# A change to a kernel

A Trainium2 kernel in raw Bass. Each change is traced through the code before it is run; then its result is given, and at the end why.

## The inputs

From the reference program:

~~~python
kernel_name = 'mk_adaln_ffn_d1_seqx_r2_3c370b'
_drawn_inputs = setup_inputs
def setup_inputs(seed: int=0):
    np.random.seed(seed)
    _w = jnp.asarray
    def _rec_inputs():
        import jax
        import jax.numpy as jnp
        _rk = jax.random.key(seed)
        x = -0.0003929 + 0.9999 * jax.random.normal(jax.random.fold_in(_rk, 1), (128, 128, 512), jnp.float32)
        _lenS = 128 - jax.random.randint(jax.random.fold_in(_rk, 7), (128,), 0, max(1, 128 // 4) + 1, jnp.int32)
        _lenS2 = 128 - jax.random.randint(jax.random.fold_in(_rk, 8), (128,), 0, max(1, 128 // 4) + 1, jnp.int32)
        itok_B_0_63 = jax.random.randint(jax.random.fold_in(_rk, 11), (128,), 0, 64, jnp.int32)
        return (x, itok_B_0_63)
    x, itok_B_0_63 = _rec_inputs()
    def _L0_cond_setup():
        import jax, jax.numpy as jnp
        import numpy as np
        NUM_CATEGORIES = 64
        INPUT_DIM = 512
        HIDDEN_DIM = 512
        B = 128
        S = 64
        key = jax.random.key(seed)
        kx, kc, kw = jax.random.split(key, 3)
        x = jax.random.normal(kx, (B, S, INPUT_DIM), dtype=jnp.float32)
        cat_ids = jax.random.randint(kc, (B,), 0, NUM_CATEGORIES, dtype=jnp.int32)
        W = 0.02 * jax.random.normal(kw, (NUM_CATEGORIES, INPUT_DIM, HIDDEN_DIM), dtype=jnp.float32)
        b = jnp.zeros((NUM_CATEGORIES, HIDDEN_DIM), dtype=jnp.float32)
        return {'x': x, 'cat_ids': cat_ids, 'W': W, 'b': b}
    _L0_cond_all = _L0_cond_setup()
    _L0_cond_in = {k: v for k, v in _L0_cond_all.items() if k in ('W', 'b')}
    del _L0_cond_all
    def _L0_ffn_setup():
        import jax, jax.numpy as jnp
        import numpy as np
        EPS = 1e-08
        key = jax.random.key(seed)
        kx, kw = jax.random.split(key)
        x = jax.random.normal(kx, (8, 2048, 512), dtype=jnp.float32)
        weight = jax.random.normal(kw, (512, 512), dtype=jnp.float32) * (1.0 / np.sqrt(512))
        return {'x': x, 'weight': weight}
    _L0_ffn_all = _L0_ffn_setup()
    _L0_ffn_in = {k: v for k, v in _L0_ffn_all.items() if k in ('weight',)}
    del _L0_ffn_all
    return {'x': x, 'itok_B_0_63': itok_B_0_63, 'L0_cond_W': _L0_cond_in['W'], 'L0_cond_b': _L0_cond_in['b'], 'L0_ffn_weight': _L0_ffn_in['weight']}
def setup_inputs(seed=0):
    import zlib
    import numpy as np
    out = dict(_drawn_inputs(seed))
    spreads = {'L0_cond_b': (0.0, 0.1)}
    factors = {}
    for name, (base, spread) in spreads.items():
        noise = np.random.default_rng([zlib.crc32(name.encode()), seed]).standard_normal(out[name].shape)
        drawn = base * np.exp(spread * noise) if base else spread * noise
        out[name] = jnp.asarray(drawn.astype(out[name].dtype))
    for name, factor in factors.items():
        out[name] = (out[name] * factor).astype(out[name].dtype)
    return out
~~~

## The kernel

This version passes the check below.

~~~python
import concourse.bass as bass
from concourse import mybir
from contextlib import ExitStack
F32 = mybir.dt.float32
F32R = mybir.dt.float32r
BF16 = mybir.dt.bfloat16
I32 = mybir.dt.int32
I16 = mybir.dt.int16
ALU = mybir.AluOpType
ACT = mybir.ActivationFunctionType
AX = mybir.AxisListType
P = 128
EPS = 1e-8
LEVELS = 127.0
HALF_OFFSET = 2.0**14
ROUNDER = 1.5 * 2.0**23 + HALF_OFFSET
NEW, W_OFFSET, BIAS_OFFSET, CATEGORY, COLUMNS = 0, 1, 2, 3, 4
def adaln_ffn(nc, xx, itok, cond_w, cond_b, ffn_t, out):
    B, S, D = out.shape
    C, _, W_FREE = cond_w.shape
    H = cond_b.shape[1]
    O = ffn_t.shape[1] // (H // P)
    KD, KH = D // P, H // P
    assert B == P and S == P and O == D and W_FREE == KD * H
    U = 8
    W_RING, BIAS_RING, XT_RING, Q_RING, STAT_RING = 4, 8, 4, 4, 4
    COND_BANKS, PS_RING = 4, 2
    LO_AHEAD, HI_AHEAD, W_AHEAD, XX_AHEAD = 3, 4, 6, 4
    X_AHEAD, SEED_AHEAD, Y_BEHIND, STORE_BEHIND = 2, 2, 2, 3
    PIECES = 2
    PIECE = W_FREE // PIECES
    BUSY = 12
    ctx = ExitStack()
    with ctx:
        def sb(name, shape, dt=F32):
            return ctx.enter_context(nc.sbuf_tensor("sb_" + name, shape, dt))
        def sem(name):
            return ctx.enter_context(nc.semaphore(name))
        w_raw = sb("w_raw", [P, W_RING * W_FREE])
        w_hi = sb("w_hi", [P, W_RING * W_FREE], F32R)
        w_lo = sb("w_lo", [P, W_RING * W_FREE], F32R)
        bias = sb("bias", [P, BIAS_RING * H])
        x_both = sb("x_both", [P, U, 2 * D])
        xT_hi = sb("xT_hi", [P, XT_RING, D], F32R)
        xT_lo = sb("xT_lo", [P, XT_RING, D], F32R)
        a_rounded = sb("a_rounded", [P, Q_RING, H])
        aT = sb("aT", [P, Q_RING, H], BF16)
        absmax = sb("absmax", [P, STAT_RING])
        a_step = sb("a_step", [P, STAT_RING])
        a_inv = sb("a_inv", [P, STAT_RING])
        y_scale = sb("y_scale", [P, STAT_RING])
        ident = sb("ident", [P, P])
        ident_bf = sb("ident_bf", [P, P], BF16)
        ones = sb("ones", [P, P])
        zeros = sb("zeros", [P, H], BF16)
        rounder = sb("rounder", [P, 1])
        free_index = sb("free_index", [P, P])
        part_index = sb("part_index", [P, 1])
        cat_row_i = sb("cat_row_i", [P, B], I32)
        cat_col_i = sb("cat_col_i", [P, 1], I32)
        cat_row = sb("cat_row", [P, B])
        cat_col = sb("cat_col", [P, 1])
        key_row = sb("key_row", [P, B])
        key_col = sb("key_col", [P, 1])
        key_below = sb("key_below", [P, B])
        cat_below = sb("cat_below", [P, B])
        first_ids = sb("first_ids", [1, 3], I32)
        n_below = sb("n_below", [P, 1])
        rank = sb("rank", [P, 1])
        is_first = sb("is_first", [P, 1], BF16)
        later_cat = sb("later_cat", [P, B], BF16)
        place = sb("place", [P, B], BF16)
        cat_col_bf = sb("cat_col_bf", [P, 1], BF16)
        part_index_bf = sb("part_index_bf", [P, 1], BF16)
        n_cats_below = sb("n_cats_below", [P, 1], I32)
        slots = sb("slots", [P, 2], I32)
        w_offset_col = sb("w_offset_col", [P, 1], BF16)
        bias_offset_col = sb("bias_offset_col", [P, 1], BF16)
        table = sb("table", [1, B, COLUMNS], I32)
        element_table = sb("element_table", [1, B], I32)
        ffn_raw = sb("ffn_raw", [P, KH * O])
        ffn_abs = sb("ffn_abs", [P, KH * O], BF16)
        ffn_sum = sb("ffn_sum", [P, 1])
        w_scale = sb("w_scale", [P, 1])
        w_step = sb("w_step", [P, 1])
        half_up = sb("half_up", [P, 1])
        half_down = sb("half_down", [P, 1])
        ffn_minus = sb("ffn_minus", [P, KH * O], BF16)
        ffnT = sb("ffnT", [P, KH, O], BF16)
        marks = sb("marks", [P, 1])
        def ps(name, dt=F32, n=512):
            return ctx.enter_context(nc.psum_tensor("ps_" + name, [P, n], dt))
        cond_ps = [ps(f"cond{n}") for n in range(COND_BANKS)]
        y_ps = [ps(f"y{n}") for n in range(PS_RING)]
        aT_ps = [ps(f"aT{n}", BF16, 1024) for n in range(PS_RING)]
        cat_row_loaded = sem("cat_row_loaded")
        cat_col_loaded = sem("cat_col_loaded")
        ffn_loaded = sem("ffn_loaded")
        xT0_loaded = sem("xT0_loaded")
        w0_loaded = [sem(f"w0_loaded{k}") for k in range(KD)]
        bias0_loaded = sem("bias0_loaded")
        x_loaded = [sem(f"x_loaded{n}") for n in range(U)]
        w_loaded = [sem(f"w_loaded{n}") for n in range(U)]
        stored = [sem(f"stored{n}") for n in range(U)]
        consts_done = sem("consts_done")
        start_dve = sem("start_dve")
        first_there = sem("first_there")
        placed = sem("placed")
        offsets_there = sem("offsets_there")
        ffn_summed = sem("ffn_summed")
        ffn_sum_mm_done = sem("ffn_sum_mm_done")
        ffn_scaled = sem("ffn_scaled")
        ffn_minus_done = sem("ffn_minus_done")
        ffn_ternary = sem("ffn_ternary")
        table_done = sem("table_done")
        elements_done = sem("elements_done")
        counts_mm_done = sem("counts_mm_done")
        elements_mm_done = sem("elements_mm_done")
        table_mm_done = sem("table_mm_done")
        banks_opened = sem("banks_opened")
        w0_hi_done = sem("w0_hi_done")
        w0_lo_done = sem("w0_lo_done")
        x_taken = sem("x_taken")
        absmax_taken = sem("absmax_taken")
        x_hi_done = sem("x_hi_done")
        x_lo_done = sem("x_lo_done")
        w_hi_done = sem("w_hi_done")
        w_lo_done = sem("w_lo_done")
        bias_seeded = sem("bias_seeded")
        cond_mm_done = sem("cond_mm_done")
        absmax_done = sem("absmax_done")
        a_step_done = sem("a_step_done")
        a_inv_done = sem("a_inv_done")
        y_scale_done = sem("y_scale_done")
        a_rounded_done = sem("a_rounded_done")
        aT_done = sem("aT_done")
        aT_moved = sem("aT_moved")
        y_mm_done = sem("y_mm_done")
        y_done = sem("y_done")
        block = ctx.enter_context(nc.Block())
        def row_of(eng, step, first, n):
            _, values = nc.values_load_multi_w_load_instructions(
                table[0:1, bass.ds(step, 1), first:first + n].rearrange("a s c -> a (s c)"),
                engines=[eng.engine], skip_runtime_bounds_check_because=
                "the table's entries are clamped or ranks among 128 when it is computed")
            return values
        def bounded(eng, value, most):
            return nc.s_assert_within(value, 0, most, skip_runtime_bounds_check_because=
                                      "the table's entries are clamped categories, ranks and slots")
        def element_of(eng, step):
            _, (element,) = nc.values_load_multi_w_load_instructions(
                element_table[0:1, bass.ds(step, 1)], engines=[eng.engine],
                skip_runtime_bounds_check_because="the elements of the table are ranks among 128")
            return bounded(eng, element, B - 1)
        def w_slot(eng, step):
            new, offset = row_of(eng, step, NEW, 2)
            return bounded(eng, new, 1), bounded(eng, offset, (W_RING - 1) * W_FREE)
        def over_steps(eng, body):
            for u in range(U):
                body(0, u, True, False)
            with eng.Fori(1, B // U - 1) as group:
                r0 = eng.snap(group * U)
                for u in range(U):
                    body(r0, u, False, False)
            for u in range(U):
                body(B - U, u, False, True)
        def x_landed(step, n):
            return (step - n) * (16 // U) + 16
        def w_landed(step, n):
            return (step - n) * (32 // U) + (0 if n == 0 else 32)
        @block.sync
        def _(sp):
            sp.dma_start(cat_row_i[:, :], itok.rearrange("(a b) -> a b", a=1).to_broadcast([P, B])).then_inc(cat_row_loaded, 16)
            sp.dma_start(cat_col_i[:, :], itok.rearrange("(p a) -> p a", a=1)).then_inc(cat_col_loaded, 16)
            sp.dma_start(ffn_raw[:, :], ffn_t[:, :]).then_inc(ffn_loaded, 16)
            def store(step, n):
                element = element_of(sp, step)
                sp.wait_ge(y_done, step + 1)
                sp.dma_start(out[bass.ds(element, 1), :, :].rearrange("a s o -> (a s) o"),
                             x_both[:, n, 0:O]).then_inc(stored[n], 16)
            def load_x(element, n):
                sp.dma_start(x_both[:, n, :],
                             xx[bass.ds(element, 1), :, :].rearrange("a s d -> (a s) d")).then_inc(x_loaded[n], 16)
            def load_w(step, n, freed):
                new, w_offset, bias_offset, category = row_of(sp, step, NEW, 4)
                new = bounded(sp, new, 1)
                w_offset = bounded(sp, w_offset, (W_RING - 1) * W_FREE)
                bias_offset = bounded(sp, bias_offset, (BIAS_RING - 1) * H)
                category = bounded(sp, category, C - 1)
                with sp.If(new > 0):
                    if freed is not None:
                        sp.wait_ge(w_lo_done, freed)
                    sp.dma_start(w_raw[:, bass.ds(w_offset, W_FREE)],
                                 cond_w[bass.ds(category, 1), :, :].rearrange("c p f -> (c p) f"),
                                 ).then_inc(w_loaded[n], 16)
                    sp.dma_start(bias[:, bass.ds(bias_offset, H)],
                                 cond_b[bass.ds(category, 1), :].to_broadcast([P, H])).then_inc(w_loaded[n], 16)
                with sp.Else():
                    sp.sem_inc(w_loaded[n], 32)
            sp.wait_ge(first_there, 1)
            _, (category, _, element) = nc.values_load_multi_w_load_instructions(
                first_ids[0:1, 0:3], engines=[sp.engine], skip_runtime_bounds_check_because=
                "a clamped category, and an element among 128")
            element = bounded(sp, element, B - 1)
            category = bounded(sp, category, C - 1)
            sp.dma_start(x_both[:, 0, D:2 * D],
                         xx[bass.ds(element, 1), :, D:2 * D].rearrange("a s d -> (a s) d")).then_inc(xT0_loaded, 16)
            for k in range(KD):
                sp.dma_start(w_raw[:, k * H:(k + 1) * H],
                             cond_w[bass.ds(category, 1), :, k * H:(k + 1) * H].rearrange("c p f -> (c p) f"),
                             ).then_inc(w0_loaded[k], 16)
                if k == 0:
                    sp.dma_start(bias[:, 0:H], cond_b[bass.ds(category, 1), :].to_broadcast([P, H])
                                 ).then_inc(bias0_loaded, 16)
            sp.dma_start(x_both[:, 0, 0:D],
                         xx[bass.ds(element, 1), :, 0:D].rearrange("a s d -> (a s) d")).then_inc(x_loaded[0], 16)
            sp.wait_ge(elements_done, 1)
            load_x(element_of(sp, 1), 1)
            sp.wait_ge(table_done, 1)
            for step in range(1, W_RING):
                load_w(step, step, None)
                if step + 1 < XX_AHEAD:
                    load_x(element_of(sp, step + 1), step + 1)
            for step in range(W_RING, W_AHEAD):
                if step == W_RING:
                    sp.wait_ge(w0_lo_done, KD)
                load_w(step, step, None if step == W_RING else PIECES * (step - W_RING))
            def body(r0, u, first, last):
                r = r0 + u
                if not first or u >= STORE_BEHIND:
                    store(r - STORE_BEHIND, (u - STORE_BEHIND) % U)
                if not last or u + XX_AHEAD < U:
                    n = (u + XX_AHEAD) % U
                    element = element_of(sp, r + XX_AHEAD)
                    if not first or u + XX_AHEAD >= U:
                        sp.wait_ge(stored[n], (r + XX_AHEAD - U - n) * (16 // U) + 16)
                    load_x(element, n)
                if not last or u + W_AHEAD < U:
                    load_w(r + W_AHEAD, (u + W_AHEAD) % U, (r + W_AHEAD - W_RING) * PIECES)
            over_steps(sp, body)
            for u in range(U - STORE_BEHIND, U):
                store(B - U + u, u)
            for n in range(U):
                sp.wait_ge(stored[n], 16 * (B // U))
        @block.gpsimd
        def _(pool):
            pool.memset(ident[:, :], 1.0).then_inc(consts_done, 1)
            pool.memset(ones[:, :], 1.0).then_inc(consts_done, 1)
            pool.memset(rounder[:, :], ROUNDER).then_inc(consts_done, 1)
            pool.iota(free_index[:, :], [[1, P]], base=0, channel_multiplier=0,
                      allow_small_or_imprecise_dtypes=True).then_inc(consts_done, 1)
            pool.iota(part_index[:, :], [[1, 1]], base=0, channel_multiplier=1,
                      allow_small_or_imprecise_dtypes=True).then_inc(consts_done, 1)
            pool.memset(zeros[:, :], 0.0).then_inc(consts_done, 1)
            pool.wait_ge(consts_done, 6)
            pool.affine_select(out=ident[:, :], in_=ident[:, :], compare_op=ALU.is_equal, fill=0.0,
                               base=0, pattern=[[-1, P]], channel_multiplier=1).then_inc(consts_done, 1)
            def split_x(step, n):
                if n == 0 and type(step) is int and step == 0:
                    pool.wait_ge(xT0_loaded, 16)
                else:
                    pool.wait_ge(x_loaded[n], x_landed(step, n))
                    pool.sem_inc(x_taken, 1)
                m = n % XT_RING
                pool.tensor_copy(xT_hi[:, m, :], x_both[:, n, D:2 * D]).then_inc(x_hi_done, 1)
                pool.wait_ge(x_hi_done, step + 1)
                pool.tensor_tensor(xT_lo[:, m, :], x_both[:, n, D:2 * D], xT_hi[:, m, :].bitcast(F32),
                                   ALU.subtract).then_inc(x_lo_done, 1)
            for step in range(X_AHEAD):
                split_x(step, step)
            def body(r0, u, first, last):
                r = r0 + u
                if not last or u + X_AHEAD < U:
                    if not first or u + X_AHEAD >= XT_RING:
                        pool.wait_ge(cond_mm_done, r + X_AHEAD - XT_RING + 1)
                    split_x(r + X_AHEAD, (u + X_AHEAD) % U)
                s = u % STAT_RING
                if first and u == 0:
                    pool.wait_ge(ffn_scaled, 1)
                pool.wait_ge(absmax_done, r + 1)
                pool.sem_inc(absmax_taken, 1)
                pool.tensor_scalar(y_scale[:, s:s + 1], absmax[:, s:s + 1], EPS, w_step[:, 0:1],
                                   ALU.add, ALU.mult).then_inc(y_scale_done, 1)
            over_steps(pool, body)
        @block.scalar
        def _(act):
            def bias_slot(step):
                (bias_offset,) = row_of(act, step, BIAS_OFFSET, 1)
                return bounded(act, bias_offset, (BIAS_RING - 1) * H)
            def seed(bias_offset, n):
                act.activation(cond_ps[n % COND_BANKS][:, :], bias[:, bass.ds(bias_offset, H)],
                               ACT.Copy).then_inc(bias_seeded, 1)
            def split_high(new, offset, step, n):
                with act.If(new > 0):
                    act.wait_ge(w_loaded[n], w_landed(step, n))
                    for piece in range(PIECES):
                        at = offset + piece * PIECE
                        act.activation(w_hi[:, bass.ds(at, PIECE)], w_raw[:, bass.ds(at, PIECE)],
                                       ACT.Copy).then_inc(w_hi_done, 1)
                with act.Else():
                    if type(step) is not int or step > 1:
                        act.wait_ge(w_hi_done, (step - 1) * PIECES)
                    act.sem_inc(w_hi_done, PIECES)
            act.wait_ge(consts_done, 3)
            act.activation(marks[:, 0:1], rounder[:, :], ACT.Abs)
            act.wait_ge(elements_mm_done, 1)
            act.activation(element_table[:, :], y_ps[1][0:1, 0:B], ACT.Copy).then_inc(elements_done, 1)
            act.wait_ge(ffn_loaded, 16)
            act.activation(ffn_abs[:, :], ffn_raw[:, :], ACT.Abs,
                           accum_out=ffn_sum[:, 0:1]).then_inc(ffn_summed, 1)
            for k in range(KD):
                act.wait_ge(w0_loaded[k], 16)
                act.activation(w_hi[:, k * H:(k + 1) * H], w_raw[:, k * H:(k + 1) * H],
                               ACT.Copy).then_inc(w0_hi_done, 1)
                if k == 0:
                    act.wait_ge(banks_opened, COND_BANKS)
                    act.wait_ge(bias0_loaded, 16)
                    seed(0, 0)
            act.wait_ge(table_done, 1)
            for step in range(1, HI_AHEAD):
                new, offset = w_slot(act, step)
                if step < SEED_AHEAD:
                    bias_offset = bias_slot(step)
                split_high(new, offset, step, step)
                if step < SEED_AHEAD:
                    act.wait_ge(w_loaded[step], 32)
                    seed(bias_offset, step)
            def move(step, n, first):
                act.wait_ge(aT_done, step + 1)
                if not first or n >= Q_RING:
                    act.wait_ge(y_mm_done, step - Q_RING + 1)
                act.activation(aT[:, n % Q_RING, :], aT_ps[n % PS_RING][:, 0:H].bitcast(I16), ACT.Copy,
                               bias=-HALF_OFFSET).then_inc(aT_moved, 1)
            def body(r0, u, first, last):
                r = r0 + u
                if not first or u:
                    move(r - 1, (u - 1) % U, first)
                if not first or u >= Q_RING:
                    act.wait_ge(aT_done, r - Q_RING + 1)
                act.wait_ge(a_inv_done, r + 1)
                act.activation(a_rounded[:, u % Q_RING, :], cond_ps[u % COND_BANKS][:, :], ACT.Identity,
                               bias=rounder[:, 0:1], scale=a_inv[:, u % STAT_RING:u % STAT_RING + 1]).then_inc(a_rounded_done, 1)
                if last and u == U - 1:
                    move(r, u, False)
                if not last or u + SEED_AHEAD < U:
                    bias_offset = bias_slot(r + SEED_AHEAD)
                    n = (u + SEED_AHEAD) % U
                    act.wait_ge(w_loaded[n], w_landed(r + SEED_AHEAD, n))
                    seed(bias_offset, n)
                if not last or u + HI_AHEAD < U:
                    new, offset = w_slot(act, r + HI_AHEAD)
                    split_high(new, offset, r + HI_AHEAD, (u + HI_AHEAD) % U)
            over_steps(act, body)
        @block.vector
        def _(dve):
            begun = [0]
            def begin(instruction):
                begun[0] += 1
                instruction.then_inc(start_dve, 1)
            def done():
                dve.wait_ge(start_dve, begun[0])
            dve.wait_ge(cat_row_loaded, 16)
            begin(dve.tensor_scalar(cat_row[:, :], cat_row_i[:, :], 0.0, float(C - 1), ALU.max, ALU.min))
            dve.wait_ge(consts_done, 7)
            done()
            begin(dve.scalar_tensor_tensor(key_row[:, :], cat_row[:, :], float(B), free_index[:, :], ALU.mult, ALU.add))
            begin(dve.tensor_reduce(first_ids[0:1, 0:1], cat_row[0:1, :], AX.X, ALU.min))
            done()
            begin(dve.tensor_reduce(first_ids[0:1, 1:2], key_row[0:1, :], AX.X, ALU.min))
            done()
            dve.tensor_scalar(first_ids[0:1, 2:3], first_ids[0:1, 1:2], B - 1, None, ALU.bitwise_and).then_inc(first_there, 1)
            dve.wait_ge(cat_col_loaded, 16)
            begin(dve.tensor_scalar(cat_col[:, :], cat_col_i[:, :], 0.0, float(C - 1), ALU.max, ALU.min))
            done()
            begin(dve.scalar_tensor_tensor(key_col[:, :], cat_col[:, :], float(B), part_index[:, :], ALU.mult, ALU.add))
            begin(dve.tensor_scalar(cat_below[:, :], cat_row[:, :], cat_col[:, 0:1], None, ALU.is_lt))
            begin(dve.tensor_scalar(later_cat[:, :], cat_row[:, :], cat_col[:, 0:1], None, ALU.is_gt))
            done()
            begin(dve.tensor_copy(cat_col_bf[:, :], cat_col[:, :]))
            begin(dve.tensor_copy(part_index_bf[:, :], part_index[:, :]))
            begin(dve.tensor_scalar(key_below[:, :], key_row[:, :], key_col[:, 0:1], None, ALU.is_lt))
            begin(dve.tensor_reduce(n_below[:, :], cat_below[:, :], AX.X, ALU.add))
            done()
            begin(dve.tensor_reduce(rank[:, :], key_below[:, :], AX.X, ALU.add))
            done()
            begin(dve.tensor_tensor(is_first[:, :], rank[:, :], n_below[:, :], ALU.is_equal))
            begin(dve.tensor_scalar(place[:, :], free_index[:, :], rank[:, 0:1], None, ALU.is_equal))
            done()
            dve.sem_inc(placed, 1)
            dve.wait_ge(counts_mm_done, 1)
            begin(dve.tensor_copy(n_cats_below[:, :], y_ps[0][:, 0:1]))
            done()
            begin(dve.tensor_scalar(slots[:, 0:1], n_cats_below[:, :], W_RING - 1, None, ALU.bitwise_and))
            begin(dve.tensor_scalar(slots[:, 1:2], n_cats_below[:, :], BIAS_RING - 1, None, ALU.bitwise_and))
            done()
            begin(dve.tensor_scalar(w_offset_col[:, :], slots[:, 0:1], float(W_FREE), None, ALU.mult))
            begin(dve.tensor_scalar(bias_offset_col[:, :], slots[:, 1:2], float(H), None, ALU.mult))
            begin(dve.tensor_copy(ident_bf[:, :], ident[:, :]))
            done()
            dve.sem_inc(offsets_there, 1)
            dve.wait_ge(table_mm_done, 1)
            dve.tensor_copy(table[:, :, :].rearrange("a b c -> a (b c)"), cond_ps[COND_BANKS - 1][0:1, :]).then_inc(table_done, 1)
            for k in range(KD):
                dve.wait_ge(w0_hi_done, k + 1)
                dve.tensor_tensor(w_lo[:, k * H:(k + 1) * H], w_raw[:, k * H:(k + 1) * H],
                                  w_hi[:, k * H:(k + 1) * H].bitcast(F32), ALU.subtract).then_inc(w0_lo_done, 1)
            def split_low(new, offset, step):
                with dve.If(new > 0):
                    for piece in range(PIECES):
                        at = offset + piece * PIECE
                        dve.wait_ge(w_hi_done, (step - 1) * PIECES + piece + 1)
                        dve.tensor_tensor(w_lo[:, bass.ds(at, PIECE)], w_raw[:, bass.ds(at, PIECE)],
                                          w_hi[:, bass.ds(at, PIECE)].bitcast(F32), ALU.subtract).then_inc(w_lo_done, 1)
                with dve.Else():
                    if type(step) is not int or step > 1:
                        dve.wait_ge(w_lo_done, (step - 1) * PIECES)
                    dve.sem_inc(w_lo_done, PIECES)
            dve.wait_ge(table_done, 1)
            for step in range(1, LO_AHEAD):
                new, offset = w_slot(dve, step)
                split_low(new, offset, step)
            def ternary_begin():
                dve.wait_ge(ffn_sum_mm_done, 1)
                begin(dve.tensor_scalar(w_scale[:, :], y_ps[0][:, 8:9], 1.0 / (O * H), EPS, ALU.mult, ALU.add))
                done()
                begin(dve.tensor_scalar(half_up[:, :], w_scale[:, :], 0.5, None, ALU.mult))
                begin(dve.tensor_scalar(half_down[:, :], w_scale[:, :], -0.5, None, ALU.mult))
                dve.tensor_scalar(w_step[:, :], w_scale[:, :], 1.0 / LEVELS, None, ALU.mult).then_inc(ffn_scaled, 1)
                done()
                dve.tensor_scalar(ffn_minus[:, :], ffn_raw[:, :], half_down[:, 0:1], None,
                                  ALU.is_lt).then_inc(ffn_minus_done, 1)
            def ternary_end():
                dve.wait_ge(ffn_minus_done, 1)
                dve.scalar_tensor_tensor(ffnT[:, :, :].rearrange("p k o -> p (k o)"), ffn_raw[:, :], half_up[:, 0:1],
                                         ffn_minus[:, :], ALU.is_gt, ALU.subtract).then_inc(ffn_ternary, 1)
            def result(step, n):
                s = n % STAT_RING
                dve.wait_ge(y_mm_done, step + 1)
                dve.wait_ge(y_scale_done, step + 1)
                dve.scalar_tensor_tensor(x_both[:, n, 0:O], y_ps[n % PS_RING][:, :], y_scale[:, s:s + 1],
                                         x_both[:, n, 0:D], ALU.mult, ALU.add).then_inc(y_done, 1)
            def body(r0, u, first, last):
                r = r0 + u
                s = u % STAT_RING
                dve.wait_ge(cond_mm_done, r + 1)
                dve.tensor_reduce(absmax[:, s:s + 1], cond_ps[u % COND_BANKS][:, :], AX.X, ALU.max,
                                  apply_absolute_value=True).then_inc(absmax_done, 1)
                dve.wait_ge(absmax_done, r + 1)
                dve.tensor_scalar(a_step[:, s:s + 1], absmax[:, s:s + 1], EPS, 1.0 / LEVELS,
                                  ALU.add, ALU.mult).then_inc(a_step_done, 1)
                dve.wait_ge(a_step_done, r + 1)
                dve.reciprocal(a_inv[:, s:s + 1], a_step[:, s:s + 1]).then_inc(a_inv_done, 1)
                if first and u == 0:
                    ternary_begin()
                elif first and u == 1:
                    ternary_end()
                else:
                    if first and u == Y_BEHIND:
                        dve.wait_ge(x_loaded[0], 16)
                    result(r - Y_BEHIND, (u - Y_BEHIND) % U)
                if not last or u + LO_AHEAD < U:
                    new, offset = w_slot(dve, r + LO_AHEAD)
                    split_low(new, offset, r + LO_AHEAD)
            over_steps(dve, body)
            for u in range(U - Y_BEHIND, U):
                result(B - U + u, u)
        @block.tensor
        def _(pe):
            def open_bank(n):
                pe.matmul(cond_ps[n][:, :], zeros[:, 0:P], zeros[:, :], start=True, stop=True,
                          skip_group_check=True).then_inc(banks_opened, 1)
            pe.wait_ge(consts_done, 6)
            for n in range(COND_BANKS - 1):
                open_bank(n)
            pe.wait_ge(placed, 1)
            pe.matmul(y_ps[0][:, 0:1], later_cat[:, :], is_first[:, :], start=True, stop=True).then_inc(counts_mm_done, 1)
            pe.matmul(y_ps[1][0:1, 0:B], part_index_bf[:, 0:1], place[:, :], start=True, stop=True).then_inc(elements_mm_done, 1)
            table_ps = cond_ps[COND_BANKS - 1][0:1, :].rearrange("a (b c) -> a b c", c=COLUMNS)
            pe.matmul(table_ps[:, :, NEW], is_first[:, 0:1], place[:, :], start=True, stop=False, skip_group_check=True)
            pe.matmul(table_ps[:, :, CATEGORY], cat_col_bf[:, 0:1], place[:, :], start=False, stop=False, skip_group_check=True)
            pe.wait_ge(offsets_there, 1)
            pe.matmul(table_ps[:, :, W_OFFSET], w_offset_col[:, 0:1], place[:, :], start=False, stop=False, skip_group_check=True)
            pe.matmul(table_ps[:, :, BIAS_OFFSET], bias_offset_col[:, 0:1], place[:, :], start=False, stop=True,
                      skip_group_check=True).then_inc(table_mm_done, 1)
            def keep_busy(n):
                for _ in range(n):
                    pe.matmul(y_ps[1][:, :], zeros[:, 0:P], zeros[:, :], start=True, stop=True)
            pe.wait_ge(elements_done, 1)
            keep_busy(BUSY // 2)
            pe.wait_ge(table_done, 1)
            open_bank(COND_BANKS - 1)
            pe.wait_ge(ffn_summed, 1)
            pe.matmul(y_ps[0][:, 8:9], ones[:, :], ffn_sum[:, :], start=True, stop=True).then_inc(ffn_sum_mm_done, 1)
            keep_busy(BUSY - BUSY // 2)
            def second_product(step, n, first):
                pe.wait_ge(aT_moved, step + 1)
                if first and n == 0:
                    pe.wait_ge(ffn_ternary, 1)
                if not first or n >= PS_RING:
                    pe.wait_ge(y_done, step - PS_RING + 1)
                for k in range(KH):
                    last_mm = pe.matmul(y_ps[n % PS_RING][:, :], aT[:, n % Q_RING, k * P:(k + 1) * P],
                                        ffnT[:, k, :], start=(k == 0), stop=(k == KH - 1))
                last_mm.then_inc(y_mm_done, 1)
            def a_transpose(step, n, first):
                pe.wait_ge(a_rounded_done, step + 1)
                if not first or n >= PS_RING:
                    pe.wait_ge(aT_moved, step - PS_RING + 1)
                low = a_rounded[:, n % Q_RING, :].bitcast(BF16).rearrange("p (h two) -> p h two", two=2)
                for k in range(KH):
                    last_t = pe.transpose(aT_ps[n % PS_RING][:, k * P:(k + 1) * P],
                                          low[:, k * P:(k + 1) * P, 0], ident_bf[:, :])
                last_t.then_inc(aT_done, 1)
            def body(r0, u, first, last):
                r = r0 + u
                _, offset = w_slot(pe, r)
                start = first and u == 0
                pe.wait_ge(x_lo_done, r + 1)
                pe.wait_ge(bias_seeded, r + 1)
                n = u % XT_RING
                for k in range(KD):
                    if start:
                        pe.wait_ge(w0_lo_done, k + 1)
                    elif k * PIECES % KD == 0:
                        pe.wait_ge(w_lo_done, (r - 1) * PIECES + k * PIECES // KD + 1)
                    x_hi_k = xT_hi[:, n, k * P:(k + 1) * P]
                    x_lo_k = xT_lo[:, n, k * P:(k + 1) * P]
                    w_hi_k = w_hi[:, bass.ds(offset + k * H, H)]
                    w_lo_k = w_lo[:, bass.ds(offset + k * H, H)]
                    ps_cond = cond_ps[u % COND_BANKS][:, :]
                    pe.matmul(ps_cond, x_hi_k, w_hi_k, start=False, stop=False, skip_group_check=True)
                    pe.matmul(ps_cond, x_hi_k, w_lo_k, start=False, stop=False, skip_group_check=True)
                    last_mm = pe.matmul(ps_cond, x_lo_k, w_hi_k, start=False, stop=(k == KD - 1), skip_group_check=True)
                last_mm.then_inc(cond_mm_done, 1)
                if not first or u >= 1:
                    a_transpose(r - 1, (u - 1) % U, first)
                if not first or u >= Y_BEHIND:
                    second_product(r - Y_BEHIND, (u - Y_BEHIND) % U, first)
                if last and u == U - 1:
                    second_product(r - 1, u - 1, False)
                    a_transpose(r, u, False)
                    second_product(r, u, False)
            over_steps(pe, body)
def kernel(x, itok_B_0_63, L0_cond_W, L0_cond_b, L0_ffn_weight):
    import numpy as np
    import concourse.bacc as bacc
    from concourse.bass_utils import run_bass_kernel_spmd
    nc = bacc.Bacc("TRN2", target_bir_lowering=False, num_devices=1)
    x, w, ffn = np.asarray(x), np.asarray(L0_cond_W), np.asarray(L0_ffn_weight)
    B, S, D = x.shape
    C, _, H = w.shape
    O = ffn.shape[0]
    x_t = x.reshape(B, S, D // P, P).transpose(0, 3, 2, 1).reshape(B, P, D // P * S)
    w_rows = w.reshape(C, D // P, P, H).transpose(0, 2, 1, 3).reshape(C, P, D // P * H)
    ffn_rows = ffn.T.reshape(H // P, P, O).transpose(1, 0, 2).reshape(P, H // P * O)
    arrays, args = {}, []
    given = {"xx": np.concatenate([x, x_t], axis=2), "itok": itok_B_0_63, "cond_w": w_rows, "cond_b": L0_cond_b, "ffn_t": ffn_rows}
    for name, a in given.items():
        a = np.ascontiguousarray(a)
        arrays[name] = a
        args.append(nc.dram_tensor(name, a.shape, mybir.dt.from_np(a.dtype), kind="ExternalInput").ap())
    out = nc.dram_tensor("out", x.shape, mybir.dt.float32, kind="ExternalOutput").ap()
    adaln_ffn(nc, *args, out)
    return run_bass_kernel_spmd(nc, [arrays], core_ids=[0]).results[0]["out"]
~~~

## The check

Each version is built for the chip and then run in the instruction-level simulator with its race detector on. The run must end, and the outputs must be finite and agree with the reference within bounds. A version can fail by a data race, a semaphore race, a deadlock, NaN or inf, wrong values, a read of memory that it has not written, or a refusal by the build. The simulator fills memory that was never written with NaN and refuses most reads of bytes that still belong to an earlier tile.

## Change 1, to the kernel above

~~~diff
--- before.py
+++ after.py
@@ -14,19 +14,19 @@
 LEVELS = 127.0
 HALF_OFFSET = 2.0**14
 ROUNDER = 1.5 * 2.0**23 + HALF_OFFSET
-NEW, W_OFFSET, BIAS_OFFSET, CATEGORY, COLUMNS = 0, 1, 2, 3, 4
+NEW, W_OFFSET, CATEGORY, COLUMNS = 0, 1, 2, 4
 def adaln_ffn(nc, xx, itok, cond_w, cond_b, ffn_t, out):
     B, S, D = out.shape
     C, _, W_FREE = cond_w.shape
     H = cond_b.shape[1]
     O = ffn_t.shape[1] // (H // P)
     KD, KH = D // P, H // P
-    assert B == P and S == P and O == D and W_FREE == KD * H
+    assert B == P and S == P and O == D and 2 * C == P and W_FREE == KD * H
     U = 8
-    W_RING, BIAS_RING, XT_RING, Q_RING, STAT_RING = 4, 8, 4, 4, 4
+    W_RING, XT_RING, Q_RING, STAT_RING = 4, 4, 4, 4
     COND_BANKS, PS_RING = 4, 2
     LO_AHEAD, HI_AHEAD, W_AHEAD, XX_AHEAD = 3, 4, 6, 4
-    X_AHEAD, SEED_AHEAD, Y_BEHIND, STORE_BEHIND = 2, 2, 2, 3
+    X_AHEAD, Y_BEHIND, STORE_BEHIND = 2, 2, 3
     PIECES = 2
     PIECE = W_FREE // PIECES
     BUSY = 12
@@ -39,7 +39,12 @@
         w_raw = sb("w_raw", [P, W_RING * W_FREE])
         w_hi = sb("w_hi", [P, W_RING * W_FREE], F32R)
         w_lo = sb("w_lo", [P, W_RING * W_FREE], F32R)
-        bias = sb("bias", [P, BIAS_RING * H])
+        bias_raw = sb("bias_raw", [P, H])
+        bias_parts = sb("bias_parts", [P, H], F32R)
+        bias_high = sb("bias_high", [P, H], F32R)
+        chosen = sb("chosen", [P, B])
+        chosen_now = sb("chosen_now", [P, XT_RING], F32R)
+        part_category = sb("part_category", [P, 1])
         x_both = sb("x_both", [P, U, 2 * D])
         xT_hi = sb("xT_hi", [P, XT_RING, D], F32R)
         xT_lo = sb("xT_lo", [P, XT_RING, D], F32R)
@@ -73,9 +78,8 @@
         cat_col_bf = sb("cat_col_bf", [P, 1], BF16)
         part_index_bf = sb("part_index_bf", [P, 1], BF16)
         n_cats_below = sb("n_cats_below", [P, 1], I32)
-        slots = sb("slots", [P, 2], I32)
+        slots = sb("slots", [P, 1], I32)
         w_offset_col = sb("w_offset_col", [P, 1], BF16)
-        bias_offset_col = sb("bias_offset_col", [P, 1], BF16)
         table = sb("table", [1, B, COLUMNS], I32)
         element_table = sb("element_table", [1, B], I32)
         ffn_raw = sb("ffn_raw", [P, KH * O])
@@ -98,7 +102,12 @@
         ffn_loaded = sem("ffn_loaded")
         xT0_loaded = sem("xT0_loaded")
         w0_loaded = [sem(f"w0_loaded{k}") for k in range(KD)]
-        bias0_loaded = sem("bias0_loaded")
+        bias_loaded = sem("bias_loaded")
+        bias_high_done = sem("bias_high_done")
+        bias_low_done = sem("bias_low_done")
+        chosen_mm_done = sem("chosen_mm_done")
+        chosen_done = sem("chosen_done")
+        chosen_moved = sem("chosen_moved")
         x_loaded = [sem(f"x_loaded{n}") for n in range(U)]
         w_loaded = [sem(f"w_loaded{n}") for n in range(U)]
         stored = [sem(f"stored{n}") for n in range(U)]
@@ -117,7 +126,6 @@
         counts_mm_done = sem("counts_mm_done")
         elements_mm_done = sem("elements_mm_done")
         table_mm_done = sem("table_mm_done")
-        banks_opened = sem("banks_opened")
         w0_hi_done = sem("w0_hi_done")
         w0_lo_done = sem("w0_lo_done")
         x_taken = sem("x_taken")
@@ -126,7 +134,6 @@
         x_lo_done = sem("x_lo_done")
         w_hi_done = sem("w_hi_done")
         w_lo_done = sem("w_lo_done")
-        bias_seeded = sem("bias_seeded")
         cond_mm_done = sem("cond_mm_done")
         absmax_done = sem("absmax_done")
         a_step_done = sem("a_step_done")
@@ -167,12 +174,14 @@
         def x_landed(step, n):
             return (step - n) * (16 // U) + 16
         def w_landed(step, n):
-            return (step - n) * (32 // U) + (0 if n == 0 else 32)
+            return (step - n) * (16 // U) + (0 if n == 0 else 16)
         @block.sync
         def _(sp):
             sp.dma_start(cat_row_i[:, :], itok.rearrange("(a b) -> a b", a=1).to_broadcast([P, B])).then_inc(cat_row_loaded, 16)
             sp.dma_start(cat_col_i[:, :], itok.rearrange("(p a) -> p a", a=1)).then_inc(cat_col_loaded, 16)
             sp.dma_start(ffn_raw[:, :], ffn_t[:, :]).then_inc(ffn_loaded, 16)
+            for part in range(2):
+                sp.dma_start(bias_raw[part * C:(part + 1) * C, :], cond_b[:, :]).then_inc(bias_loaded, 16)
             def store(step, n):
                 element = element_of(sp, step)
                 sp.wait_ge(y_done, step + 1)
@@ -182,10 +191,9 @@
                 sp.dma_start(x_both[:, n, :],
                              xx[bass.ds(element, 1), :, :].rearrange("a s d -> (a s) d")).then_inc(x_loaded[n], 16)
             def load_w(step, n, freed):
-                new, w_offset, bias_offset, category = row_of(sp, step, NEW, 4)
+                new, w_offset, category = row_of(sp, step, NEW, 3)
                 new = bounded(sp, new, 1)
                 w_offset = bounded(sp, w_offset, (W_RING - 1) * W_FREE)
-                bias_offset = bounded(sp, bias_offset, (BIAS_RING - 1) * H)
                 category = bounded(sp, category, C - 1)
                 with sp.If(new > 0):
                     if freed is not None:
@@ -193,10 +201,8 @@
                     sp.dma_start(w_raw[:, bass.ds(w_offset, W_FREE)],
                                  cond_w[bass.ds(category, 1), :, :].rearrange("c p f -> (c p) f"),
                                  ).then_inc(w_loaded[n], 16)
-                    sp.dma_start(bias[:, bass.ds(bias_offset, H)],
-                                 cond_b[bass.ds(category, 1), :].to_broadcast([P, H])).then_inc(w_loaded[n], 16)
                 with sp.Else():
-                    sp.sem_inc(w_loaded[n], 32)
+                    sp.sem_inc(w_loaded[n], 16)
             sp.wait_ge(first_there, 1)
             _, (category, _, element) = nc.values_load_multi_w_load_instructions(
                 first_ids[0:1, 0:3], engines=[sp.engine], skip_runtime_bounds_check_because=
@@ -209,9 +215,6 @@
                 sp.dma_start(w_raw[:, k * H:(k + 1) * H],
                              cond_w[bass.ds(category, 1), :, k * H:(k + 1) * H].rearrange("c p f -> (c p) f"),
                              ).then_inc(w0_loaded[k], 16)
-                if k == 0:
-                    sp.dma_start(bias[:, 0:H], cond_b[bass.ds(category, 1), :].to_broadcast([P, H])
-                                 ).then_inc(bias0_loaded, 16)
             sp.dma_start(x_both[:, 0, 0:D],
                          xx[bass.ds(element, 1), :, 0:D].rearrange("a s d -> (a s) d")).then_inc(x_loaded[0], 16)
             sp.wait_ge(elements_done, 1)
@@ -284,12 +287,6 @@
             over_steps(pool, body)
         @block.scalar
         def _(act):
-            def bias_slot(step):
-                (bias_offset,) = row_of(act, step, BIAS_OFFSET, 1)
-                return bounded(act, bias_offset, (BIAS_RING - 1) * H)
-            def seed(bias_offset, n):
-                act.activation(cond_ps[n % COND_BANKS][:, :], bias[:, bass.ds(bias_offset, H)],
-                               ACT.Copy).then_inc(bias_seeded, 1)
             def split_high(new, offset, step, n):
                 with act.If(new > 0):
                     act.wait_ge(w_loaded[n], w_landed(step, n))
@@ -305,6 +302,9 @@
             act.activation(marks[:, 0:1], rounder[:, :], ACT.Abs)
             act.wait_ge(elements_mm_done, 1)
             act.activation(element_table[:, :], y_ps[1][0:1, 0:B], ACT.Copy).then_inc(elements_done, 1)
+            act.wait_ge(bias_loaded, 32)
+            act.activation(bias_high[:, :], bias_raw[:, :], ACT.Copy).then_inc(bias_high_done, 1)
+            act.activation(bias_parts[0:C, :], bias_raw[0:C, :], ACT.Copy).then_inc(bias_high_done, 1)
             act.wait_ge(ffn_loaded, 16)
             act.activation(ffn_abs[:, :], ffn_raw[:, :], ACT.Abs,
                            accum_out=ffn_sum[:, 0:1]).then_inc(ffn_summed, 1)
@@ -312,19 +312,10 @@
                 act.wait_ge(w0_loaded[k], 16)
                 act.activation(w_hi[:, k * H:(k + 1) * H], w_raw[:, k * H:(k + 1) * H],
                                ACT.Copy).then_inc(w0_hi_done, 1)
-                if k == 0:
-                    act.wait_ge(banks_opened, COND_BANKS)
-                    act.wait_ge(bias0_loaded, 16)
-                    seed(0, 0)
             act.wait_ge(table_done, 1)
             for step in range(1, HI_AHEAD):
                 new, offset = w_slot(act, step)
-                if step < SEED_AHEAD:
-                    bias_offset = bias_slot(step)
                 split_high(new, offset, step, step)
-                if step < SEED_AHEAD:
-                    act.wait_ge(w_loaded[step], 32)
-                    seed(bias_offset, step)
             def move(step, n, first):
                 act.wait_ge(aT_done, step + 1)
                 if not first or n >= Q_RING:
@@ -342,11 +333,6 @@
                                bias=rounder[:, 0:1], scale=a_inv[:, u % STAT_RING:u % STAT_RING + 1]).then_inc(a_rounded_done, 1)
                 if last and u == U - 1:
                     move(r, u, False)
-                if not last or u + SEED_AHEAD < U:
-                    bias_offset = bias_slot(r + SEED_AHEAD)
-                    n = (u + SEED_AHEAD) % U
-                    act.wait_ge(w_loaded[n], w_landed(r + SEED_AHEAD, n))
-                    seed(bias_offset, n)
                 if not last or u + HI_AHEAD < U:
                     new, offset = w_slot(act, r + HI_AHEAD)
                     split_high(new, offset, r + HI_AHEAD, (u + HI_AHEAD) % U)
@@ -391,15 +377,22 @@
             begin(dve.tensor_copy(n_cats_below[:, :], y_ps[0][:, 0:1]))
             done()
             begin(dve.tensor_scalar(slots[:, 0:1], n_cats_below[:, :], W_RING - 1, None, ALU.bitwise_and))
-            begin(dve.tensor_scalar(slots[:, 1:2], n_cats_below[:, :], BIAS_RING - 1, None, ALU.bitwise_and))
             done()
             begin(dve.tensor_scalar(w_offset_col[:, :], slots[:, 0:1], float(W_FREE), None, ALU.mult))
-            begin(dve.tensor_scalar(bias_offset_col[:, :], slots[:, 1:2], float(H), None, ALU.mult))
+            begin(dve.tensor_scalar(part_category[:, :], part_index[:, :], float(C), float(-C), ALU.is_ge, ALU.mult))
             begin(dve.tensor_copy(ident_bf[:, :], ident[:, :]))
             done()
             dve.sem_inc(offsets_there, 1)
+            begin(dve.tensor_tensor(part_category[:, :], part_category[:, :], part_index[:, :], ALU.add))
+            done()
+            dve.wait_ge(chosen_mm_done, 1)
+            dve.tensor_scalar(chosen[:, :], cond_ps[0][:, 0:B], part_category[:, 0:1], None,
+                              ALU.is_equal).then_inc(chosen_done, 1)
             dve.wait_ge(table_mm_done, 1)
             dve.tensor_copy(table[:, :, :].rearrange("a b c -> a (b c)"), cond_ps[COND_BANKS - 1][0:1, :]).then_inc(table_done, 1)
+            dve.wait_ge(bias_high_done, 1)
+            dve.tensor_tensor(bias_parts[C:P, :], bias_raw[C:P, :], bias_high[C:P, :].bitcast(F32),
+                              ALU.subtract).then_inc(bias_low_done, 1)
             for k in range(KD):
                 dve.wait_ge(w0_hi_done, k + 1)
                 dve.tensor_tensor(w_lo[:, k * H:(k + 1) * H], w_raw[:, k * H:(k + 1) * H],
@@ -466,21 +459,17 @@
                 result(B - U + u, u)
         @block.tensor
         def _(pe):
-            def open_bank(n):
-                pe.matmul(cond_ps[n][:, :], zeros[:, 0:P], zeros[:, :], start=True, stop=True,
-                          skip_group_check=True).then_inc(banks_opened, 1)
-            pe.wait_ge(consts_done, 6)
-            for n in range(COND_BANKS - 1):
-                open_bank(n)
             pe.wait_ge(placed, 1)
             pe.matmul(y_ps[0][:, 0:1], later_cat[:, :], is_first[:, :], start=True, stop=True).then_inc(counts_mm_done, 1)
             pe.matmul(y_ps[1][0:1, 0:B], part_index_bf[:, 0:1], place[:, :], start=True, stop=True).then_inc(elements_mm_done, 1)
             table_ps = cond_ps[COND_BANKS - 1][0:1, :].rearrange("a (b c) -> a b c", c=COLUMNS)
             pe.matmul(table_ps[:, :, NEW], is_first[:, 0:1], place[:, :], start=True, stop=False, skip_group_check=True)
             pe.matmul(table_ps[:, :, CATEGORY], cat_col_bf[:, 0:1], place[:, :], start=False, stop=False, skip_group_check=True)
+            pe.matmul(table_ps[:, :, COLUMNS - 1], part_index_bf[:, 0:1], place[:, :], start=False, stop=False, skip_group_check=True)
+            pe.matmul(cond_ps[0][:, 0:B], cat_col_bf[:, 0:1].to_broadcast([P, P]), place[:, :],
+                      start=True, stop=True).then_inc(chosen_mm_done, 1)
             pe.wait_ge(offsets_there, 1)
-            pe.matmul(table_ps[:, :, W_OFFSET], w_offset_col[:, 0:1], place[:, :], start=False, stop=False, skip_group_check=True)
-            pe.matmul(table_ps[:, :, BIAS_OFFSET], bias_offset_col[:, 0:1], place[:, :], start=False, stop=True,
+            pe.matmul(table_ps[:, :, W_OFFSET], w_offset_col[:, 0:1], place[:, :], start=False, stop=True,
                       skip_group_check=True).then_inc(table_mm_done, 1)
             def keep_busy(n):
                 for _ in range(n):
@@ -488,7 +477,6 @@
             pe.wait_ge(elements_done, 1)
             keep_busy(BUSY // 2)
             pe.wait_ge(table_done, 1)
-            open_bank(COND_BANKS - 1)
             pe.wait_ge(ffn_summed, 1)
             pe.matmul(y_ps[0][:, 8:9], ones[:, :], ffn_sum[:, :], start=True, stop=True).then_inc(ffn_sum_mm_done, 1)
             keep_busy(BUSY - BUSY // 2)
@@ -516,7 +504,12 @@
                 _, offset = w_slot(pe, r)
                 start = first and u == 0
                 pe.wait_ge(x_lo_done, r + 1)
-                pe.wait_ge(bias_seeded, r + 1)
+                if start:
+                    pe.wait_ge(bias_high_done, 2)
+                    pe.wait_ge(bias_low_done, 1)
+                pe.wait_ge(chosen_moved, r + 1)
+                pe.matmul(cond_ps[u % COND_BANKS][:, :], chosen_now[:, u % XT_RING:u % XT_RING + 1].to_broadcast([P, P]),
+                          bias_parts[:, :], start=True, stop=False, skip_group_check=True)
                 n = u % XT_RING
                 for k in range(KD):
                     if start:
~~~

### Trace

1. Hunks in order.
   - Constants: `CATEGORY` becomes 2, `BIAS_OFFSET`, `BIAS_RING` and `SEED_AHEAD` go, and `2 * C == P` is asserted.
   - SBUF: `bias` goes. `bias_raw`, `bias_parts`, `bias_high`, `chosen`, `chosen_now` and `part_category` arrive, `slots` narrows to one column, and `bias_offset_col` goes.
   - Semaphores: `bias0_loaded`, `banks_opened` and `bias_seeded` go. `bias_loaded`, `bias_high_done`, `bias_low_done`, `chosen_mm_done`, `chosen_done` and `chosen_moved` arrive.
   - `w_landed`: 32 becomes 16.
   - Sync: two loads of `cond_b` into `bias_raw`, three table columns per row, one DMA per weight load, `sem_inc` of 16, and the step 0 bias DMA goes.
   - Scalar: seeding goes, and two bias roundings arrive.
   - Vector: `part_category`, `chosen` and the low half of `bias_parts` are computed.
   - Tensor: `open_bank` goes, and column 3 of the table plus a broadcast of categories into `cond_ps[0]` arrive. `body` waits on three new semaphores and opens each bank with a bias matmul.

2. Names and sizes. With C = 64 the assert holds: 2 * 64 = 128. `bias` took 8 * 512 * 4 = 16384 bytes per partition. The three new bias buffers take 6144, `chosen` 512, and the rest under 32, so the total shrinks. No surviving line uses `bias_slot`, `seed`, `bias_seeded`, `banks_opened`, `bias0_loaded` or `SEED_AHEAD`.

3. Bias load. Part 0 fills partitions 0 to 63 and part 1 fills 64 to 127, each adding 16 to `bias_loaded`. `act.wait_ge(bias_loaded, 32)` takes the full sum of both, which only two complete DMAs give.

4. Weight counts. The first trips, n = 1..5, give `w_landed(n, n)` = 16, one DMA or `sem_inc` of 16. Step 8, n = 0: 8 * 2 + 0 = 16, the first increment on `w_loaded[0]`. Step 64, n = 0: 128, which is steps 8 to 64, eight increments of 16. Step 127, n = 7: 120 * 2 + 16 = 256, sixteen increments. The counts agree.

5. Does removing the seed's wait on `w_loaded` let a later increment satisfy an earlier wait? For a new step s, `split_high` waits in act body s - 4. The sync engine increments for s + 8 in body r = s + 2, after `store(s - 1)` has waited for `y_done` >= s. That result needs `a_rounded` of step s - 1, issued by act after its wait for s. The order holds. A step that is not new has no waiter of its own.

6. Table. Columns 0, 2, 3 and 1 of bank 3 are written in that order, the first with `start=True` and the others on disjoint columns. The bits of those columns are clear after the first, so each overwrites, as the Trainium skill's PSUM page states. All 512 columns are written before the copy to `table`. `row_of(sp, step, NEW, 3)` returns new, offset and category in the order unpacked.

7. Removed `pe.wait_ge(consts_done, 6)`. Are `zeros` and `ones` still written before PE reads them? `keep_busy` comes after `elements_done`, which follows `elements_mm_done`, then `placed`, and the vector engine sends `placed` after `dve.wait_ge(consts_done, 7)`. All seven pool increments lie behind that.

8. `chosen`. `cond_ps[0][:, 0:B]` receives the category of step b on every partition, since each column of `place` has one 1. `part_category` is (index >= 64) * -64, then plus the index, with `done()` between the dependent instructions. The `is_equal` gives 1 on partitions c and c + 64. The only PSUM input is `cond_ps[0]`; the scalar lies in SBUF. PE's next write to bank 0 is in `body`, behind `table_done`, which the vector engine raises by a later copy. That access is ordered.

9. `bias_parts`. Scalar rounds all 128 partitions into `bias_high`, then copies 0 to 63 into `bias_parts`. Vector subtracts on 64 to 127 after `bias_high_done` >= 1, which the first activation meets. All operands start at partition 64, one quadrant, and the two writes are on disjoint partitions. PE waits for 2 and for 1. The bytes are all written.

10. The per-step operand. PE executes `pe.wait_ge(chosen_moved, r + 1)` and then reads `chosen_now[:, u % XT_RING:u % XT_RING + 1]`. Who writes `chosen_now`, and who increments `chosen_moved`?
   - Pool: the diff has no hunk inside this block. `split_x` still increments `x_taken`, `x_hi_done` and `x_lo_done`, and `body` increments `absmax_taken` and `y_scale_done`.
   - Scalar: increments are `elements_done`, `bias_high_done`, `ffn_summed`, `w0_hi_done`, `w_hi_done`, `aT_moved` and `a_rounded_done`.
   - Vector: `chosen_done` is raised, but nothing waits on it and no line reads `chosen`. `body` has no new line.
   - Sync and Tensor: none.
   
   The hunk offsets confirm that nothing is hidden. After the sync hunk `-209,9 +215,6` the shift is +3, and the scalar hunk opens at `-284 +287`, so no line was added to the pool block. From `-342 +333` minus 5 lines the shift is -14, matching `-391 +377`; that hunk adds 7, matching `-466 +459`. No copy from `chosen` to `chosen_now` exists.

11. First trip by hand. At r = 0, u = 0, `x_lo_done` reaches 1 through pool's `split_x(0, 0)`, `bias_high_done` is 2 and `bias_low_done` is 1. PE then waits for `chosen_moved` >= 1 with the value at 0. No instruction ever changes it. PE never issues the bias matmul, so `cond_mm_done` stays 0. Vector stops at `dve.wait_ge(cond_mm_done, 1)` in its first body and scalar at `act.wait_ge(a_inv_done, 1)`. Pool stops at `cond_mm_done` or `ffn_scaled`, and sync at a `stored`, `y_done` or `w_lo_done` wait. A middle or last trip is never reached.

12. Could something else come first? The never-written `chosen_now` is read only behind the blocked wait, so that read does not happen. A build refusal would need an operand rule. The stride-0 broadcasts as stationary operand keep dim 0 on partitions with step 0 along the free dimension, in bf16 and F32R; the Trainium skill does not say that this is barred. The F32R matmul has both operands in F32R. The prologue races examined above are all ordered.

13. Weighing. The missing increment of `chosen_moved` stops the run on every schedule, before any output is stored. A builder objection to the unwritten F32R operand or to the broadcast is only a remote possibility. The forecast is a hang at PE's first body.

Verdict before the run: it deadlocks (chance of passing: 2 in 100).

### Result

The version deadlocked.

~~~text
DeadlockException: Deadlock detected!
simulate(): machine quiescent with 16 timeline(s) still parked — deadlock:
  The program has branches, so an instruction said to be still to come may never run.
  Core 0: PE is stuck at I-3611 (Matmult, kernel.py:511): 
~~~

## Trying a fix

Steps 10 and 11 found this fault: I-3611, the Matmult at kernel.py:511, fits PE's bias product behind `chosen_moved`; the message is cut before the wait. A repair must supply the copy and its increment. `split_x` suits: it already holds back each ring slot's reuse.

~~~diff
--- before.py
+++ after.py
@@ -270,4 +270,6 @@
                 pool.tensor_tensor(xT_lo[:, m, :], x_both[:, n, D:2 * D], xT_hi[:, m, :].bitcast(F32),
                                    ALU.subtract).then_inc(x_lo_done, 1)
+                pool.tensor_copy(chosen_now[:, m:m + 1], chosen[:, bass.ds(step, 1)]).then_inc(chosen_moved, 1)
+            pool.wait_ge(chosen_done, 1)
             for step in range(X_AHEAD):
                 split_x(step, step)
~~~

Each `split_x` adds one to `chosen_moved`, so step r has r + 1. `chosen_done` depends on no later pool work, so the new wait closes no cycle. Slot reuse follows `cond_mm_done`, and the earlier transpose's `a_rounded_done` wait orders the reopened bank. Column 127 is the last one read, within `chosen`. The remaining risks are the runtime column offset on pool, and faults that the hang hid in the bias product; both look small. Chance of passing: 88 in 100.

The patched version passed the check.

The run confirms that the hang is gone and that the outputs agree; it was not made on a chip. The patch cures the fault: each step's operand now has a writer and its increment. Pool's first two splits of x now also wait for `chosen_done`, which only the copy from `chosen` needs. That wait could stand inside `split_x`, directly before that copy (not run). The hold on a ring slot's reuse is not in `split_x` itself: it is the `cond_mm_done` wait in pool's `body`, before the call.

## Why change 1 failed

A wait that no increment can meet stops its engine for good; this follows from the code. Before the change the matching wait was on `bias_seeded`, and `seed` on Scalar both wrote the bank and raised that semaphore, once per step. The Trainium skill's page on debugging hangs lists unsatisfiable semaphore waits as a cause, so a chip would hang too (not run).

The trace in hindsight. The forecast of a deadlock was right, and steps 10 and 11 decided it. Step 11 left Pool and sync too open. Pool reaches the `ffn_scaled` wait, because `u + X_AHEAD` = 2 is below 4 and its first body has no `cond_mm_done` wait. Sync cannot reach a `stored` wait: the first one, at u = 4, comes after the `y_done` wait of `store` at u = 3. The run of change 1 already settles the doubt of steps 12 and 13: it reached `simulate()`, so the build had accepted the broadcast stationary operands and the F32R matmul. That says nothing of a run on a chip. The PSUM order claimed in step 8 now also runs through `chosen_done` and `chosen_moved`.

To carry over. When a change adds a wait on a semaphore and a read of a buffer behind it, list every engine's increments of that semaphore and writes of that buffer, and check that the increments can reach the awaited count; a producer one stage upstream, such as `chosen` with `chosen_done`, does not stand in for the missing copy.
